# A change to a kernel

A Trainium2 kernel in raw Bass. Each change is traced through the code before it is run; then its result is given, and at the end why.

## The inputs

From the reference program:

~~~python
kernel_name = 'mk_perceiver_d2_seqx_r8_da69f1'
~~~

The reference program's inputs, by name, type and shape:

~~~text
x: float32 [2, 128, 128]
ctx_1024: float32 [2, 2048, 128]
mask_Bx1xSxS2_ff0: float32 [2, 1, 128, 2048]
L0_xattn_wq: float32 [128, 16, 8]
L0_xattn_wk: float32 [128, 16, 8]
L0_xattn_wv: float32 [128, 16, 8]
L0_xattn_wo: float32 [16, 8, 128]
L0_attn_W_dq: float32 [64, 128]
L0_attn_W_uq: float32 [128, 64]
L0_attn_W_dkv: float32 [64, 128]
L0_attn_W_uk: float32 [128, 64]
L0_attn_W_uv: float32 [128, 64]
L0_attn_W_o: float32 [128, 128]
L0_ffn_W: float32 [8, 128, 128]
L0_ffn_b: float32 [8, 128]
L0_ffn_logits: float32 [8]
L0_ffn_u: float32 [8]
L1_xattn_Wq: float32 [128, 128]
L1_xattn_Wk: float32 [128, 128]
L1_xattn_Wv: float32 [128, 128]
L1_xattn_Wo: float32 [128, 128]
L1_xattn_bo: float32 [128]
L1_attn_attn_w: float32 [384, 128]
L1_attn_attn_b: float32 [384]
L1_attn_out_w: float32 [128, 128]
L1_attn_out_b: float32 [128]
L1_ffn_router_weight: float32 [16, 128]
L1_ffn_e_bias: float32 [16]
L1_ffn_gate_w: float32 [16, 64, 128]
L1_ffn_up_w: float32 [16, 64, 128]
L1_ffn_down_w: float32 [16, 128, 64]
L1_ffn_sh_gate_w: float32 [128, 128]
L1_ffn_sh_up_w: float32 [128, 128]
L1_ffn_sh_down_w: float32 [128, 128]
~~~

## The kernel

This version passes the check below. Parts that the changes do not touch are left out, as marked.

~~~python
from contextlib import ExitStack
import numpy as np
import concourse.bass as bass
from concourse import mybir
F32 = mybir.dt.float32
BF16 = mybir.dt.bfloat16
U16 = mybir.dt.uint16
U32 = mybir.dt.uint32
I32 = mybir.dt.int32
ALU = mybir.AluOpType
ACT = mybir.ActivationFunctionType
AX = mybir.AxisListType
P = 128
B = 2
H = 16
HD = P // H
SK = 2048
NP = H // 2
NN = NP * B
KB = SK // P
PARTS = 3
# ... lines 22 to 25 left out
VW = 17
VP = 32
U = 4
E = 16
FB = E * 64 // P
FB1 = FB + 1
# ... lines 32 to 39 left out
PK_B = dict(wk1=0, wv1=128, wq1=256, wo1=384, w_oT=512, w_uv=640, w_uk=704, aq=768, ak=896, av=1024,
            aoT=1152, router=1280, hmask=1296, sel_o=1312, bq=1330, bk=1331)
PK_B_W = 1332
PK_C = dict(w_dq=0, w_uqT=128, w_dkv=256)
PK_C_W = 384
PK_R = dict(u=0, logits=8, bo1=16, bv=144, bout=272, ebias=400, ones=416)
# ... lines 46 to 51 stand in the diff
def perceiver_kernel(nc, packA, packB, packC, packR, packM, ffnW, ffnb, mask, ctxT, selq_d, krows_d, rep_d, out):
    with ExitStack() as ctx:
        def sb(name, shape, dt=F32):
            return ctx.enter_context(nc.sbuf_tensor(name, shape, dt))
        sems = {}
        def S(name):
            if name not in sems:
                sems[name] = ctx.enter_context(nc.semaphore(name))
            return sems[name]
        bank = ctx.enter_context(nc.psum_tensor("bank", [P, 8, 512], F32))
        kscr = nc.dram_tensor("k_scratch", (2, B, PARTS, H, HD, SK), BF16, kind="Internal").ap()
        wA = sb("wA", [P, PK_A_W])
        wB = sb("wB", [P, PK_B_W])
        wC = sb("wC", [64, PK_C_W])
        wR = sb("wR", [1, PK_R_W])
        wM = sb("wM", [P, PK_M_W])
        ctxT_s = sb("ctxT_s", [P, B * SK])
        mask_s = sb("mask_s", [P, B, SK])
        selq = sb("selq", [P, PARTS * NP * P], BF16)
        rep = sb("rep", [E, FB * P])
        ident_b = sb("ident_b", [P, P], BF16)
        two_ident = sb("two_ident", [P, 2, P])
        kparts = sb("kparts", [P, PARTS, B * SK], BF16)
        k_rest = [sb(f"k_rest{i}", [P, 512]) for i in range(2)]
        v_all = [sb(f"v_all{l}", [P, NP, B, KB, VW]) for l in range(2)]
        kpair = [sb(f"kpair{i}", [P, SK], BF16) for i in range(U)]
# ... lines 78 to 90 left out
        oT = sb("oT", [P, B * P])
        x = wA[:, 0:B * P].rearrange("p (b d) -> p b d", b=B)
# ... lines 93 to 99 stand in the diff
        xn = sb("xn", [P, B, P])
        xnT = sb("xnT", [P, B * P])
        qT = sb("qT", [P, B * P])
        kT = sb("kT", [P, B * P])
        kflat = v_all[0][:, :, :, :, :].rearrange("p a b k w -> p (a b k w)")[:, 0:B * H * P]
        kexp = kflat.rearrange("p (b h k) -> p b h k", b=B, h=H)
        s_sb = sb("s_sb", [P, 2 * 4, 512])
        pT = mask_s[:, :, :].rearrange("p b (w n) -> p (b w) n", n=512)
        v9 = sb("v9", [P, B, H, HD + 1])
        s_mx = sb("s_mx", [P, 8, 4])
        s_rec = sb("s_rec", [P, B, H])
# ... lines 111 to 118 left out
        gum = sb("gum", [1, 64])
        gidx = sb("gidx", [1, 8], U32)
# ... lines 121 to 139 left out
        combT = sb("combT", [E, B * P])
        f_t = s_sb[:, :, :].rearrange("p w n -> p (w n)")[:, 0:FB1 * 256].rearrange("p (f t) -> p f t", t=256)
        f_h = kflat[:, 0:FB1 * 256].rearrange("p (f t) -> p f t", t=256)
        f_a = kpair[0][:, :].bitcast(F32)[:, 0:512].rearrange("p (i t) -> p i t", i=2)
        f_c = pT[:, 0:4, :].rearrange("p w (i t) -> p (w i) t", t=256)
        def A_(k, w=P):
            return wA[:, PK_A[k]:PK_A[k] + w]
        def B_(k, w=P):
            return wB[:, PK_B[k]:PK_B[k] + w]
        def C_(k):
            return wC[:, PK_C[k]:PK_C[k] + P]
        def R_(k, w=P):
            return wR[0:1, PK_R[k]:PK_R[k] + w]
        ident = A_("ident")
        ones_row = R_("ones")
        sel_o = B_("sel_o", 18).rearrange("p (a c) -> p a c", a=2)
        WK = [A_("wk0"), B_("wk1")]
# ... lines 157 to 162 stand in the diff
            sp.dma_start(wA[:, :], packA).then_inc(S("in_A"), 16)
# ... lines 164 to 174 stand in the diff
                    for kp in range(PARTS):
                        sp.dma_start(kscr[l, b, kp, :, :, :],
                                     kparts[:, kp, b * SK:(b + 1) * SK]).then_inc(S(f"k_stored{b}"), 16)
            def load_k(l, p, b, u):
                for a in range(2):
                    row = a * HOFF
                    for kp in range(PARTS):
                        times = K_TIMES[kp]
                        src = kscr[l, b, kp, bass.ds(p * 2 + a, 1), :, :].rearrange("h d t -> (h d) t")
                        src = src.unsqueeze(0).to_broadcast([times, HD, SK])
                        sp.dma_start(kpair[u][row:row + times * HD, :], src).then_inc(S(f"k_loaded{u}"), 16)
                        row += times * HD
            def cross_k(l):
                for b in range(B):
                    sp.wait_ge(S(f"k_stored{b}"), 16 * PARTS * (l + 1))
                for n in range(3):
                    if l:
                        sp.wait_ge(S("b_done"), 8 * (NN * l + n - 3))
                    load_k(l, n // B, n % B, n)
                with sp.Fori(0, 3) as i:
                    for u in range(U):
                        sp.wait_ge(S("b_done"), i * 32 + (8 * (NN * l + u) + 1))
                        load_k(l, i * 2 + (u + 3) // 2, (u + 3) % B, (u + 3) % U)
                sp.wait_ge(S("b_done"), 8 * (NN * l + 12))
                load_k(l, NP - 1, 1, 3)
# ... lines 200 to 205 stand in the diff
            sp.dma_start(wsel[:, :], ffnW[bass.ds(idx, 1), :, :]).then_inc(S("in_sel"), 16)
            sp.dma_start(bsel[:, :], ffnb[bass.ds(idx, 1), :]).then_inc(S("in_sel"), 16)
            cross_k(1)
            sp.wait_ge(S("y_ready"), 2)
            sp.dma_start(out.rearrange("b t d -> t b d"), x).then_inc(S("out_done"), 16)
# ... lines 211 to 218 stand in the diff
                    pool.wait_ge(S("v_zero"), 4)
                def one(n, pp, u):
                    pool.wait_ge(S("pv_done"), n * 4 + (C_PV + 4 * NN * l - 4))
                    pool.tensor_copy(vpair[u % 2][:, :, 0:VW], pp).then_inc(S("v_pair"), 1)
                vl = v_all[l][:, :, :, :, :].rearrange("p a b k w -> p (a b k w)")
                with pool.Fori(0, 4) as i:
                    for u in range(U):
                        W = KB * VW
# ... lines 227 to 252 stand in the diff
                        .then_inc(S("krows_in"), 16)
            chain = [0]
            def link(ins):
                chain[0] += 1
                ins.then_inc(S("act_link"), 1)
# ... lines 258 to 281 stand in the diff
                act.wait_ge(S("q_proj"), l + 1)
                copy(q_f[:, :], bank[:, 1, 0:256], SCALE).then_inc(S("q_f"), 1)
                act.wait_ge(S("q_f"), l + 1)
                copy(q_parts[:, 0, :], q_f[:, :]).then_inc(S("q_high"), 1)
            def cross(l):
                g0 = NN * l
                def put_q(dst):
                    copy(dst[0:64, 0:P], bank[0:64, 6, 0:P])
                    return copy(dst[64:P, P:2 * P], bank[64:P, 6, 0:P])
# ... lines 291 to 296 left out
                def take_o(n, u):
                    act.wait_ge(S("pv_done"), n * 4 + (C_PV + 4 * g0))
                    copy(o_sb[(u + 1) % 2][:, :], bank[:, 7, 0:256]).then_inc(S("o_taken"), 1)
                def body(n, u, qm, qe):
                    take_o(n, u)
                    for j in range(8):
# ... lines 303 to 305 left out
                        act.activation(probs[:, j % 4, :], bank[:, 4 + j % 2, :], ACT.Exp) \
# ... lines 307 to 312 left out
                act.wait_ge(S("o_zero"), 1)
# ... lines 314 to 318 left out
                with act.Fori(0, 3) as i:
                    for u in range(U):
                        body(i * U + u, u, True, True)
                for u in range(U):
# ... lines 323 to 326 left out
                copy(oT[:, :], bank[:, 0, 0:256]).then_inc(S("oT"), 1)
            def self_attention(l):
                act.wait_ge(S("v_self"), l + 1)
                copy(v9[:, :, :, 0:HD], bank[:, 3, 0:256].rearrange("p (b h d) -> p b h d", b=B, d=HD)) \
                    .then_inc(S("v9"), 1)
                def s_copy(w):
# ... lines 333 to 351 stand in the diff
            act.wait_ge(S("in_A"), 16)
# ... lines 353 to 362 stand in the diff
            act.wait_ge(S("gum_shift"), 1)
# ... lines 364 to 374 stand in the diff
            self_attention(1)
            norm("n5")
# ... lines 377 to 392 stand in the diff
            def link(ins):
                chain[0] += 1
# ... lines 395 to 402 stand in the diff
                V.memset(m_rows[i][:, :], 0.0).then_inc(S("m_zero"), 1)
                V.memset(v_all[i][:, :, :, :, VW - 1:VW], 1.0).then_inc(S("v_zero"), 1)
            V.memset(o_sb[0][:, :], 1.0)
            V.memset(bank[:, 7, 0:256], 1.0).then_inc(S("o_zero"), 1)
            V.memset(onorm[:, :, :], 0.0).then_inc(S("o_div"), C_DIV)
            V.memset(v9[:, :, :, HD:HD + 1], 1.0).then_inc(S("v9_ones"), 1)
            V.memset(ones_col[:, :], 1.0).then_inc(S("exp_done"), C_EXP)
            V.memset(r_gs[:, :, :], -BIG)
# ... lines 411 to 417 stand in the diff
                for b in range(B):
# ... lines 419 to 424 stand in the diff
                link(V.tensor_scalar(yt[:, :], yt[:, :], -0.5, 1.5, ALU.mult, ALU.add))
                link(V.tensor_tensor(rstd[:, :], yt[:, :], y0[:, :], ALU.mult))
# ... lines 427 to 443 stand in the diff
                link(V.tensor_copy(q_parts[:, 1, :], q_rest[:, :]))
                V.tensor_tensor(q_parts[:, 2, :], q_rest[:, :], q_parts[:, 1, :], ALU.subtract) \
                    .then_inc(S("q_split"), 1)
            def cross(l):
                g0 = NN * l
                def maxima(n, u, w):
                    dve.wait_ge(S("a_done"), n * 4 + (4 * g0 + w + 1))
                    V.tensor_reduce(mx[u % 2][:, w // 2, w % 2:w % 2 + 1],
                                    bank[:, 2 * (w % 2):2 * (w % 2) + 2, :], AX.XY, ALU.max) \
                        .then_inc(S("max_done"), 1)
                def rows(n, u):
                    m3 = m_rows[u % 2][:, :].rearrange("q (a r) -> q a r", a=2)
                    dve.wait_ge(S("max_done"), n * 4 + (4 * g0 + 4))
                    V.tensor_reduce(negm[:, :], mx[u % 2][:, :, :], AX.X, ALU.max, negate=True) \
# ... lines 458 to 461 left out
                    V.tensor_tensor(m3[:, :, HR + 1], negm[:, :], m3[:, :, HR], ALU.subtract) \
                        .then_inc(S("m_rows"), 1)
                def divide(n, u, off, b):
# ... lines 465 to 469 left out
                    V.tensor_tensor(dst, ps[:, :, 0:HD], o_rec[:, :].unsqueeze(2).to_broadcast([P, 2, HD]), ALU.mult) \
# ... lines 471 to 484 left out
                with dve.Fori(0, 3) as i:
                    for u in range(U):
                        body(i * U + u, u, i, True, True)
                for u in range(U):
# ... lines 489 to 491 left out
                for b in range(B):
                    dve.wait_ge(S("o_out"), 2 * l + b + 1)
                    last = V.tensor_tensor(x[:, b, :], bank[:, 1 + b, 0:P], x[:, b, :], ALU.add)
                link(last)
            def self_attention(l):
                qs, ks = (("bq", "bk") if l else (None, None))
                dve.wait_ge(S("q_self"), l + 1)
                if l:
                    V.tensor_scalar(qT[:, :], bank[:, 1, 0:256], B_("bq", 1), SCALE, ALU.add, ALU.mult) \
                        .then_inc(S("qT"), 1)
                    dve.wait_ge(S("k_self"), l + 1)
                    V.tensor_scalar(kT[:, :], bank[:, 2, 0:256], B_("bk", 1), None, ALU.add).then_inc(S("kT"), 1)
                else:
                    V.tensor_scalar(qT[:, :], bank[:, 1, 0:256], SCALE, None, ALU.mult).then_inc(S("qT"), 1)
# ... lines 506 to 530 stand in the diff
                for b in range(B):
                    last = V.tensor_tensor(att[:, b, :].rearrange("p (h d) -> p h d", h=H), o9[:, b, :, 0:HD],
                                           s_rec[:, b, :].unsqueeze(2).to_broadcast([P, H, HD]), ALU.mult)
                last.then_inc(S("att"), 1)
                dve.wait_ge(S("att"), l + 1)
                if l == 0:
                    link(V.tensor_tensor(x[:, :, :], att[:, :, :], x[:, :, :], ALU.add))
                else:
# ... lines 539 to 549 stand in the diff
            V.tensor_copy(v_eff[:, :], bank[0:64, 2, 2 * P:3 * P]).then_inc(S("fold1_c"), 1)
            dve.wait_ge(S("fold2"), 1)
# ... lines 552 to 556 left out
            mflat = mask_s[:, :, :].rearrange("p b t -> p (b t)")
            V.tensor_scalar(v_scratch(s_sb), mflat, 0.0, None, ALU.not_equal, ALU.add, accum_out=flag_f[:, 0:1]) \
# ... lines 559 to 578 stand in the diff
            link(V.tensor_tensor(x[:, :, :], bank[:, 1, 0:256].rearrange("p (b d) -> p b d", b=B), x[:, :, :], ALU.add))
            norm("n3")
            query(1)
            cross(1)
            norm("n4")
            self_attention(1)
            norm("n5")
            dve.wait_ge(S("r_exp"), 1)
            link(V.tensor_scalar(r_e[:, :, :], r_e[:, :, :], 1.0, None, ALU.add))
            link(V.reciprocal(r_sc[:, :, :], r_e[:, :, :]))
            link(V.tensor_tensor(r_scb[:, :, :], r_sc[:, :, :],
                                 bank[:, 1, 64:64 + E].unsqueeze(1).to_broadcast([P, B, E]), ALU.add))
            g4 = r_scb[:, :, :].rearrange("p b (g k) -> p (b g) k", k=4)
            V.tensor_tensor(r_six[:, :, 0:3], g4[:, :, 0:3], g4[:, :, 1:4], ALU.add)
            V.tensor_tensor(r_six[:, :, 3:5], g4[:, :, 0:2], g4[:, :, 2:4], ALU.add)
            link(V.tensor_tensor(r_six[:, :, 5:6], g4[:, :, 0:1], g4[:, :, 3:4], ALU.add))
            link(V.tensor_reduce(r_gs[:, :, 0:4], r_six[:, :, :].rearrange("p (b g) s -> p b g s", b=B), AX.X, ALU.max))
# ... lines 596 to 603 left out
            link(V.tensor_tensor(r_msk[:, :, :].rearrange("p b (g k) -> p b g k", k=4),
                                 r_scb[:, :, :].rearrange("p b (g k) -> p b g k", k=4),
                                 r_gm[:, :, 0:4].unsqueeze(3).to_broadcast([P, B, GROUPS, 4]), ALU.mult))
            link(V.tensor_scalar(r_msk[:, :, :], r_msk[:, :, :], 0.0, None, ALU.add))
# ... lines 608 to 615 left out
            link(V.tensor_tensor(r_mr2[:, :, :], r_mr2[:, :, :], r_sc[:, :, :], ALU.mult))
            link(V.tensor_reduce(r_sum[:, :], r_mr2[:, :, :], AX.X, ALU.add))
            link(V.tensor_scalar(r_sum[:, :], r_sum[:, :], 1e-20, None, ALU.add))
            link(V.reciprocal(r_sum[:, :], r_sum[:, :]))
# ... lines 620 to 631 stand in the diff
        @block.tensor
        def _(pe):
# ... lines 634 to 652 stand in the diff
                    pe.wait_ge(S(f"{ph}_xn"), b + 1)
                    last = T.transpose(bank[:, 0, b * P:(b + 1) * P], xn[:, b, :], ident)
                last.then_inc(S(f"{ph}_xnTp"), 1)
                pe.wait_ge(S(f"{ph}_xnT"), 1)
            def query(l):
                mm(bank[:, 1, 0:256], WQ[l], xnT[:, :]).then_inc(S("q_proj"), 1)
            def cross(l, masked):
                g0 = NN * l
                def put(p_off, b, done, extra=None):
                    for s in range(PARTS):
                        last = mm(bank[:, 6, 0:P], selq[:, bass.ds(p_off + s * NP * P, P)],
                                  q_parts[:, s, b * P:(b + 1) * P], start=(s == 0),
                                  stop=(s == PARTS - 1 and extra is None))
                    if extra is not None:
                        last = mm(bank[:, 6, 0:P], extra, ident_b[:, :], start=False, stop=True)
# ... lines 668 to 673 left out
                def a_unit(n, u, w):
                    if w == 0:
                        pe.wait_ge(S("qm_put"), n + (g0 + 1))
                        pe.wait_ge(S(f"k_loaded{u % U}"), (n - u % U) * 24 + 96 * (g0 // U + 1))
                    if not (isinstance(n, int) and 4 * (n + g0) + w - 1 <= 0):
                        pe.wait_ge(S("max_done"), n * 4 + (4 * g0 + w - 1))
                    for h in range(2):
                        keys = slice((w % 2) * 1024 + h * 512, (w % 2) * 1024 + (h + 1) * 512)
# ... lines 682 to 747 left out
                with pe.Fori(0, 3) as i:
                    for u in range(U):
                        body(i * U + u, u, i, True, True, True)
                for u in range(U):
# ... lines 752 to 754 left out
            def cross_out(l):
# ... lines 756 to 761 left out
                for b in range(B):
                    last = mm(bank[:, 1 + b, 0:P], oT[:, b * P:(b + 1) * P], WO[l], stop=(l == 0))
                    if l:
                        last = mm(bank[:, 1 + b, 0:P], ones_row, R_("bo1"), start=False)
                    last.then_inc(S("o_out"), 1)
            def self_attention(l):
                wq, wk, wv = (B_("aq"), B_("ak"), B_("av")) if l else (w_g[:, :], wk_eff[:, :], wv_eff[:, :])
                mm(bank[:, 1, 0:256], wq, xnT[:, :]).then_inc(S("q_self"), 1)
                mm(bank[:, 2, 0:256], wk, xnT[:, :]).then_inc(S("k_self"), 1)
                for b in range(B):
                    last = mm(bank[:, 3, b * P:(b + 1) * P], xnT[:, b * P:(b + 1) * P], wv, stop=(l == 0))
                    if l:
                        last = mm(bank[:, 3, b * P:(b + 1) * P], ones_row, R_("bv"), start=False)
                last.then_inc(S("v_self"), 1)
# ... lines 776 to 782 stand in the diff
                       kexp[:, b, 4 * g:4 * g + 4, :].rearrange("p h k -> p (h k)")).then_inc(S("s_done"), 1)
                def transposes(w):
                    pe.wait_ge(S("s_exp"), 8 * l + w + 1)
                    if w >= 2:
                        pe.wait_ge(S("p_copied"), 8 * l + w - 1)
                    for h in range(4):
                        last = T.transpose(bank[:, w % 2, h * P:(h + 1) * P], s_sb[:, w, h * P:(h + 1) * P], ident)
                    last.then_inc(S("p_trans"), 1)
                def values(w):
                    b, g = w // 4, w % 4
                    pe.wait_ge(S("p_copied"), 8 * l + w + 1)
                    for h in range(4):
                        hh = 4 * g + h
                        c = (b * H + hh) * (HD + 1)
                        last = mm(bank[:, 2, c:c + HD + 1], pT[:, w, h * P:(h + 1) * P], v9[:, b, hh, :])
                    last.then_inc(S("pv_self"), 1)
# ... lines 799 to 806 stand in the diff
                            pe.wait_ge(S("v9"), l + 1)
                        transposes(w - 4)
# ... lines 809 to 811 left out
                if l:
# ... lines 813 to 817 left out
                    for b in range(B):
                        mm(bank[:, 4, b * P:(b + 1) * P], attT[:, b * P:(b + 1) * P], B_("aoT"), stop=False)
                        last = mm(bank[:, 4, b * P:(b + 1) * P], ones_row, R_("bout"), start=False)
# ... lines 821 to 831 stand in the diff
            mm(bank[:, 2, P:2 * P], C_("w_uqT"), C_("w_dq"))
            mm(bank[0:64, 2, 2 * P:3 * P], B_("w_uv", 64), B_("w_oT")).then_inc(S("fold1"), 1)
            pe.wait_ge(S("fold1_c"), 1)
            mm(bank[:, 3, 0:P], C_("w_dkv"), v_eff[:, :])
            mm(bank[0:64, 3, P:2 * P], B_("w_uk", 64), w_gT[:, :]).then_inc(S("fold2"), 1)
            pe.wait_ge(S("fold2_c"), 1)
            mm(bank[:, 2, 0:P], C_("w_dkv"), k_effT[:, :]).then_inc(S("fold3"), 1)
            pe.wait_ge(S("fold3_c"), 1)
            pe.wait_ge(S("flag_rows"), 1)
            mm(bank[0:1, 3, 0:1], flag_f[:, 0:1], ones_col[:, :]).then_inc(S("flag_sum"), 1)
            pe.wait_ge(S("flag"), 1)
            pe.wait_ge(S("q_split"), 1)
            pe.wait_ge(S("in_selq"), 16)
            pe.wait_ge(S("m_zero"), 2)
            pe.wait_ge(S("v_copied"), 8)
            entries = pe.value_load(flag_i[0:1, 0:1], min_val=0, max_val=P * B * SK)
            with pe.If(entries > 0):
                cross(0, True)
# ... lines 850 to 864 stand in the diff
            cross(1, False)
            cross_out(1)
            norm("n4")
            self_attention(1)
            norm("n5")
            for b in range(B):
                mm(bank[:, 1, b * E:(b + 1) * E], xnT[:, b * P:(b + 1) * P], B_("router", E))
# ... lines 872 to 909 stand in the diff
def constants():
    one = np.uint16(0x3F80)
    selq = np.zeros((P, PARTS, NP, P), np.uint16)
    for h in range(H):
        for s, (_, qp) in enumerate(SLOTS):
            for d in range(HD):
                selq[h * HD + d, qp, h // 2, (h % 2) * HOFF + s * HD + d] = one
# ... lines 917 to 924 left out
    hmask = np.zeros((P, H), np.float32)
    for h in range(H):
        hmask[h * HD:(h + 1) * HD, h] = 1.0
    rep = np.zeros((E, FB * P), np.float32)
    for e in range(E):
        rep[e, e * 64:(e + 1) * 64] = 1.0
    return selq.reshape(P, PARTS * NP * P), krows, sel_o.reshape(P, 18), hmask, rep
def kernel(**inp):
# ... lines 933 to 935 left out
    selq, krows, sel_o, hmask, rep = constants()
# ... lines 937 to 943 left out
    bq, bk, bv = (ab[:, i].reshape(P) for i in range(3))
    packB = np.concatenate([f["L1_xattn_Wk"].T, f["L1_xattn_Wv"].T, f["L1_xattn_Wq"].T, f["L1_xattn_Wo"].T,
# ... lines 946 to 949 left out
    packR = np.concatenate([f["L0_ffn_u"], f["L0_ffn_logits"], f["L1_xattn_bo"], bv, f["L1_attn_out_b"],
                            f["L1_ffn_e_bias"], np.ones(P, np.float32)])[None, :]
    down = np.concatenate([f["L1_ffn_down_w"].transpose(0, 2, 1).reshape(E * 64, P), f["L1_ffn_sh_down_w"].T], axis=0)
    packM = np.concatenate([f["L1_ffn_gate_w"].reshape(E * 64, P).T, f["L1_ffn_sh_gate_w"].T,
# ... lines 954 to 968 left out
~~~

## The check

Each version is built for the chip and then run in the instruction-level simulator with its race detector on. The run must end, and the outputs must be finite and agree with the reference within bounds. A version can fail by a data race, a semaphore race, a deadlock, NaN or inf, wrong values, a read of memory that it has not written, or a refusal by the build. The simulator fills memory that was never written with NaN and refuses most reads of bytes that still belong to an earlier tile.

## Change 1, to the kernel above

~~~diff
--- before.py
+++ after.py
@@ -46,6 +46,7 @@
 PK_R_W = 544
 PK_M = dict(gate=0, up=1152, down=2304)
 PK_M_W = 3456
+SA_PREP = {0: 3, 1: 4, 3: 5, 4: 6, 6: 7}
 C_EXP = 4
 C_PV = 16
 C_DIV = 1
@@ -93,7 +94,7 @@
         st = sb("st", [P, B, 6])
         mv = sb("mv", [P, B, 2])
         ve = sb("ve", [P, B])
-        lnv = sb("lnv", [P, B])
+        mhalf = sb("mhalf", [P, B])
         y0 = sb("y0", [P, B])
         yt = sb("yt", [P, B])
         rstd = sb("rstd", [P, B])
@@ -157,6 +158,12 @@
         WV = [A_("wv0"), B_("wv1")]
         WQ = [A_("wq0"), B_("wq1")]
         WO = [A_("wo0"), B_("wo1")]
+        def r_bank(k):
+            return 2 if k % 2 else 7
+        def k_bank(l, c):
+            return 6 if l else 6 + c % 2
+        def v_bank(l, c):
+            return 7 if l else 4 + c % 2
         block = ctx.enter_context(nc.Block())
         @block.sync
         def _(sp):
@@ -164,11 +171,8 @@
             for c in range(4):
                 sp.dma_start(ctxT_s[:, c * 1024:(c + 1) * 1024], ctxT[:, c * 1024:(c + 1) * 1024]) \
                     .then_inc(S(f"in_ctx{c}"), 16)
-            sp.dma_start(wR[:, :], packR).then_inc(S("in_R"), 16)
             for b in range(B):
                 sp.dma_start(mask_s[:, b, :], mask[b, 0, :, :]).then_inc(S("in_mask"), 16)
-            sp.dma_start(wM[:, :], packM).then_inc(S("in_M"), 16)
-            sp.dma_start(rep[:, :], rep_d).then_inc(S("in_M"), 16)
             def store_k(l):
                 for b in range(B):
                     sp.wait_ge(S("k_low"), 8 * l + 4 * b + 4)
@@ -200,6 +204,8 @@
             sp.wait_ge(S("krows_in"), 16 * 2 * U)
             store_k(0)
             cross_k(0)
+            sp.dma_start(wM[:, :], packM).then_inc(S("in_M"), 16)
+            sp.dma_start(rep[:, :], rep_d).then_inc(S("in_M"), 16)
             store_k(1)
             sp.wait_ge(S("idx"), 1)
             idx = sp.value_load(gidx[0:1, 0:1], min_val=0, max_val=7)
@@ -211,8 +217,17 @@
             sp.wait_ge(S("out_done"), 16)
         @block.gpsimd
         def _(pool):
+            pool.memset(mhalf[:, :], -0.5).then_inc(S("mhalf"), 1)
             for i in range(2):
                 pool.memset(vpair[i][:, :, :], 0.0).then_inc(S("v_zero"), 1)
+            def norm(ph):
+                pool.wait_ge(S(f"{ph}_var"), 1)
+                pool.tensor_tensor(y0[:, :], ve[:, :], mhalf[:, :], ALU.pow).then_inc(S(f"{ph}_y0"), 1)
+            def prep_k(l, c):
+                pool.wait_ge(S("k_mid"), 8 * l + c + 1)
+                cols = slice(c * 512, (c + 1) * 512)
+                pool.tensor_tensor(kparts[:, 2, cols], k_rest[c % 2][:, :], kparts[:, 1, cols], ALU.subtract) \
+                    .then_inc(S("k_low"), 1)
             def cross_v(l):
                 pool.wait_ge(S("v_copied"), 8 * (l + 1))
                 if l == 0:
@@ -227,26 +242,43 @@
                         src = vl[:, bass.ds(i * (U * W) + u * W, W)].rearrange("p (k w) -> p k w", w=VW)
                         one(i * U + u, src, u)
             def causal(l):
+                pool.wait_ge(S("kT"), l + 1)
+                pool.tensor_tensor(kexp[:, 1, :, :], kT[:, P:2 * P].unsqueeze(1).to_broadcast([P, H, P]),
+                                   B_("hmask", H).unsqueeze(2).to_broadcast([P, H, P]), ALU.mult) \
+                    .then_inc(S("kexp1"), 1)
                 for w in range(8):
+                    if l == 0 and w in SA_PREP:
+                        prep_k(1, SA_PREP[w])
                     pool.wait_ge(S("s_copied"), 8 * l + w + 1)
                     v = s_sb[:, w, :].rearrange("p (h k) -> p h k", h=4)
                     pool.affine_select(out=v, in_=v, compare_op=ALU.is_ge, fill=(-BIG if l == 0 else -10000.0),
                                        base=0, pattern=[[0, 4], [-1, P]], channel_multiplier=1) \
                         .then_inc(S("s_masked"), 1)
+            pool.wait_ge(S("mhalf"), 1)
+            norm("n0")
+            for c in range(8):
+                prep_k(0, c)
             cross_v(0)
+            norm("n1")
+            for c in range(3):
+                prep_k(1, c)
             causal(0)
+            norm("n2")
+            norm("n3")
             cross_v(1)
+            norm("n4")
             causal(1)
+            norm("n5")
             for f in range(FB):
                 pool.wait_ge(S("f_inner"), f + 1)
                 pool.wait_ge(S("f_weight"), f // 2 + 1)
                 pool.tensor_tensor(f_h[:, f, :], f_h[:, f, :], f_c[:, f, :], ALU.mult).then_inc(S("f_scaled"), 1)
         @block.scalar
         def _(act):
+            act.dma_start(wR[:, :], packR).then_inc(S("in_R"), 16)
+            act.dma_start(selq[:, :].bitcast(U16), selq_d).then_inc(S("in_selq"), 16)
+            act.dma_start(wB[:, :], packB).then_inc(S("in_B"), 16)
             act.dma_start(wC[:, :], packC).then_inc(S("in_C"), 16)
-            act.dma_start(wB[:, :], packB).then_inc(S("in_B"), 16)
-            act.dma_start(selq[:, :].bitcast(U16), selq_d).then_inc(S("in_selq"), 16)
-            act.wait_ge(S("k_zero"), U)
             for i in range(U):
                 for a in range(2):
                     act.dma_start(kpair[i][a * HOFF + HR:(a + 1) * HOFF, :].bitcast(U16), krows_d) \
@@ -258,24 +290,18 @@
                 act.wait_ge(S("act_link"), chain[0])
             def copy(dst, src, scale=1.0):
                 return act.activation(dst, src, ACT.Copy, scale=scale)
-            def prep(l, c):
+            def prep_k(l, c):
                 k = 8 * l + c
                 act.wait_ge(S("k_proj"), k + 1)
                 if l and c % 4 == 0:
                     act.wait_ge(S(f"k_stored{c // 4}"), 16 * PARTS)
-                copy(kparts[:, 0, c * 512:(c + 1) * 512], bank[:, 6, :]).then_inc(S("k_high"), 1)
-                act.wait_ge(S("k_rest1"), k + 1)
-                copy(kparts[:, 1, c * 512:(c + 1) * 512], k_rest[c % 2][:, :]).then_inc(S("k_mid"), 1)
-                act.wait_ge(S("v_proj"), k + 1)
+                copy(kparts[:, 0, c * 512:(c + 1) * 512], bank[:, k_bank(l, c), :]).then_inc(S("k_high"), 1)
+            def prep_v(l, c):
+                act.wait_ge(S("v_proj"), 8 * l + c + 1)
                 b, kb = c // 4, (c % 4) * 4
-                for i in range(4):
-                    last = copy(v_all[l][:, :, b, kb + i, 0:16],
-                                bank[:, 7, i * P:(i + 1) * P].rearrange("p (a w) -> p a w", a=NP))
-                last.then_inc(S("v_copied"), 1)
+                copy(v_all[l][:, :, b, kb:kb + 4, 0:16].rearrange("p a k w -> p k a w"),
+                     bank[:, v_bank(l, c), :].rearrange("p (k a w) -> p k a w", k=4, a=NP)).then_inc(S("v_copied"), 1)
             def norm(ph):
-                act.wait_ge(S(f"{ph}_var"), 1)
-                link(act.activation(lnv[:, :], ve[:, :], ACT.Ln))
-                act.activation(y0[:, :], lnv[:, :], ACT.Exp, scale=-0.5).then_inc(S(f"{ph}_y0"), 1)
                 act.wait_ge(S(f"{ph}_xnTp"), 1)
                 copy(xnT[:, :], bank[:, 0, 0:256]).then_inc(S(f"{ph}_xnT"), 1)
             def query(l):
@@ -333,19 +359,20 @@
                     act.wait_ge(S("s_done"), 8 * l + w + 1)
                     copy(s_sb[:, w, :], bank[:, 4 + w % 2, :]).then_inc(S("s_copied"), 1)
                 def s_exp(w):
-                    act.wait_ge(S("s_max"), 8 * l + w + 1)
-                    for h in range(4):
-                        last = act.activation(s_sb[:, w, h * P:(h + 1) * P], s_sb[:, w, h * P:(h + 1) * P],
-                                              ACT.Exp, bias=s_mx[:, w, h:h + 1])
-                    last.then_inc(S("s_exp"), 1)
-                for w in range(8 + 3):
+                    act.wait_ge(S("s_sub"), 8 * l + w + 1)
+                    act.activation(s_sb[:, w, :], s_sb[:, w, :], ACT.Exp).then_inc(S("s_exp"), 1)
+                def p_copy(w):
+                    act.wait_ge(S("p_trans"), 8 * l + w + 1)
+                    copy(pT[:, w, :], bank[:, w % 2, :]).then_inc(S("p_copied"), 1)
+                for w in range(8 + 6):
+                    if l == 0 and w in SA_PREP:
+                        prep_k(1, SA_PREP[w])
                     if w < 8:
                         s_copy(w)
-                    if w >= 3:
+                    if 3 <= w < 11:
                         s_exp(w - 3)
-                    if l == 0:
-                        if w < 8:
-                            prep(1, w)
+                    if w >= 6 and w % 2 == 0:
+                        p_copy(w - 5)
                 if l:
                     act.wait_ge(S("attT_p"), 1)
                     copy(attT[:, :], bank[:, 3, 0:256]).then_inc(S("attT"), 1)
@@ -353,10 +380,6 @@
             copy(ident_b[:, :], ident)
             copy(two_ident[:, 0, :], ident)
             copy(two_ident[:, 1, :], ident).then_inc(S("idents"), 1)
-            norm("n0")
-            query(0)
-            for c in range(8):
-                prep(0, c)
             act.wait_ge(S("in_R"), 16)
             link(act.activation(gum[:, 0:8], R_("u", 8), ACT.Ln))
             act.activation(gum[:, 8:16], gum[:, 0:8], ACT.Ln, scale=-1.0).then_inc(S("gum_ln"), 1)
@@ -364,11 +387,27 @@
             act.activation(gum[:, 24:32], gum[:, 16:24], ACT.Exp).then_inc(S("gum_exp"), 1)
             act.wait_ge(S("gum_sum"), 1)
             act.activation(gum[:, 33:34], gum[:, 32:33], ACT.Ln).then_inc(S("gum_lse"), 1)
+            norm("n0")
+            for c in range(4):
+                prep_k(0, c)
+            query(0)
+            for c in range(4, 8):
+                prep_k(0, c)
+            for c in range(8):
+                prep_v(0, c)
             cross(0)
+            for c in range(3):
+                prep_k(1, c)
             norm("n1")
             self_attention(0)
+            for c in range(3):
+                prep_v(1, c)
             norm("n2")
+            for c in range(3, 6):
+                prep_v(1, c)
             norm("n3")
+            for c in range(6, 8):
+                prep_v(1, c)
             query(1)
             cross(1)
             norm("n4")
@@ -377,16 +416,20 @@
             act.wait_ge(S("r_logits"), 1)
             act.activation(r_e[:, :, :], bank[:, 1, 0:2 * E].rearrange("p (b e) -> p b e", b=B),
                            ACT.Exp, scale=-1.0).then_inc(S("r_exp"), 1)
-            for f in range(FB1):
+            def tanh(f):
                 act.wait_ge(S("f_done"), f + 1)
-                act.activation(f_t[:, f, :], bank[:, 3 + f % 3, 0:256], ACT.Tanh, scale=0.5) \
+                act.activation(f_t[:, f, :], bank[:, 3 + f % 4, 0:256], ACT.Tanh, scale=0.5) \
                     .then_inc(S("f_tanh"), 1)
+            for f in range(4):
+                tanh(f)
             act.wait_ge(S("combT_p"), 1)
             copy(combT[:, :], bank[0:E, 2, 0:256]).then_inc(S("combT"), 1)
-            for f in range(FB // 2):
-                act.wait_ge(S("rep_done"), f + 1)
-                copy(f_c[:, 2 * f:2 * f + 2, :], bank[:, 6 + f % 2, :].rearrange("p (i t) -> p i t", i=2)) \
-                    .then_inc(S("f_weight"), 1)
+            for f in range(4, FB1):
+                tanh(f)
+                if f - 4 < FB // 2:
+                    act.wait_ge(S("rep_done"), f - 3)
+                    copy(f_c[:, 2 * f - 8:2 * f - 6, :], bank[:, r_bank(f - 4), :].rearrange("p (i t) -> p i t", i=2)) \
+                        .then_inc(S("f_weight"), 1)
         @block.vector
         def _(dve):
             chain = [0]
@@ -395,8 +438,6 @@
                 ins.then_inc(S("dve_link"), 1)
                 dve.wait_ge(S("dve_link"), chain[0])
             V = nc.vector
-            for i in range(U):
-                V.memset(kpair[i][:, :].bitcast(U32), 0).then_inc(S("k_zero"), 1)
             for i in range(2):
                 V.memset(q_max[i][:, :], 0.0).then_inc(S("q_zero"), 1)
                 V.memset(q_exp[i][:, :], 0.0).then_inc(S("q_zero"), 1)
@@ -411,7 +452,7 @@
             V.memset(r_top[:, :, :], BIG)
             V.memset(r_top4[:, :, :], BIG).then_inc(S("pv_done"), C_PV)
             dve.wait_ge(S("pv_done"), C_PV)
-            def norm(ph):
+            def norm(ph, between=()):
                 for b in range(B):
                     last = V.bn_stats(st[:, b, :], x[:, b, :])
                 link(last)
@@ -419,6 +460,8 @@
                     last = V.bn_aggr(mv[:, b, :], st[:, b, :])
                 link(last)
                 V.tensor_scalar(ve[:, :], mv[:, :, 1], EPS, None, ALU.add).then_inc(S(f"{ph}_var"), 1)
+                for c in between:
+                    prep_k(1, c)
                 dve.wait_ge(S(f"{ph}_y0"), 1)
                 link(V.tensor_tensor(yt[:, :], y0[:, :], y0[:, :], ALU.mult))
                 link(V.tensor_tensor(yt[:, :], yt[:, :], ve[:, :], ALU.mult))
@@ -427,17 +470,16 @@
                 for b in range(B):
                     V.tensor_scalar(xn[:, b, :], x[:, b, :], mv[:, b, 0:1], rstd[:, b:b + 1],
                                     ALU.subtract, ALU.mult).then_inc(S(f"{ph}_xn"), 1)
-            def prep(l, c):
+            def prep_k(l, c):
                 k = 8 * l + c
                 cols = slice(c * 512, (c + 1) * 512)
                 dve.wait_ge(S("k_high"), k + 1)
                 if k >= 2:
                     dve.wait_ge(S("k_low"), k - 1)
-                V.tensor_tensor(k_rest[c % 2][:, :], bank[:, 6, :], kparts[:, 0, cols], ALU.subtract) \
+                V.tensor_tensor(k_rest[c % 2][:, :], bank[:, k_bank(l, c), :], kparts[:, 0, cols], ALU.subtract) \
                     .then_inc(S("k_rest1"), 1)
-                dve.wait_ge(S("k_mid"), k + 1)
-                V.tensor_tensor(kparts[:, 2, cols], k_rest[c % 2][:, :], kparts[:, 1, cols], ALU.subtract) \
-                    .then_inc(S("k_low"), 1)
+                dve.wait_ge(S("k_rest1"), k + 1)
+                V.tensor_copy(kparts[:, 1, cols], k_rest[c % 2][:, :]).then_inc(S("k_mid"), 1)
             def query(l):
                 dve.wait_ge(S("q_high"), l + 1)
                 link(V.tensor_tensor(q_rest[:, :], q_f[:, :], q_parts[:, 0, :], ALU.subtract))
@@ -506,25 +548,31 @@
                     dve.wait_ge(S("k_self"), l + 1)
                     V.tensor_copy(kT[:, :], bank[:, 2, 0:256]).then_inc(S("kT"), 1)
                 dve.wait_ge(S("kT"), l + 1)
-                for b in range(B):
-                    V.tensor_tensor(kexp[:, b, :, :],
-                                    kT[:, b * P:(b + 1) * P].unsqueeze(1).to_broadcast([P, H, P]),
-                                    B_("hmask", H).unsqueeze(2).to_broadcast([P, H, P]), ALU.mult) \
-                        .then_inc(S("kexp"), 1)
+                for g in range(4):
+                    V.tensor_tensor(kexp[:, 0, 4 * g:4 * g + 4, :],
+                                    kT[:, 0:P].unsqueeze(1).to_broadcast([P, 4, P]),
+                                    B_("hmask", H)[:, 4 * g:4 * g + 4].unsqueeze(2).to_broadcast([P, 4, P]), ALU.mult) \
+                        .then_inc(S("kexp0"), 1)
                 def s_max(w):
                     dve.wait_ge(S("s_masked"), 8 * l + w + 1)
-                    V.tensor_reduce(s_mx[:, w, :], s_sb[:, w, :].rearrange("p (h k) -> p h k", h=4), AX.X, ALU.max,
-                                    negate=True).then_inc(S("s_max"), 1)
+                    V.tensor_reduce(s_mx[:, w, :], s_sb[:, w, :].rearrange("p (h k) -> p h k", h=4), AX.X, ALU.max) \
+                        .then_inc(S("s_max"), 1)
+                def s_sub(w):
+                    dve.wait_ge(S("s_max"), 8 * l + w + 1)
+                    v = s_sb[:, w, :].rearrange("p (h k) -> p h k", h=4)
+                    V.tensor_tensor(v, v, s_mx[:, w, :].unsqueeze(2).to_broadcast([P, 4, P]), ALU.subtract) \
+                        .then_inc(S("s_sub"), 1)
                 def p_copy(w):
                     dve.wait_ge(S("p_trans"), 8 * l + w + 1)
                     V.tensor_copy(pT[:, w, :], bank[:, w % 2, :]).then_inc(S("p_copied"), 1)
                 for w in range(8 + 4):
                     if w < 8:
                         s_max(w)
-                    if w >= 4:
+                        s_sub(w)
+                    if l == 0 and w in SA_PREP:
+                        prep_k(1, SA_PREP[w])
+                    if w >= 4 and w % 2 == 0:
                         p_copy(w - 4)
-                    if l == 0 and w < 8:
-                        prep(1, w)
                 dve.wait_ge(S("pv_self"), 8 * l + 8)
                 o9 = bank[:, 2, 0:B * H * 9].rearrange("p (b h c) -> p b h c", b=B, c=HD + 1)
                 link(V.reciprocal(s_rec[:, :, :], o9[:, :, :, HD]))
@@ -539,11 +587,25 @@
                     dve.wait_ge(S("att_out"), 1)
                     link(V.tensor_tensor(x[:, :, :], bank[:, 4, 0:256].rearrange("p (b d) -> p b d", b=B), x[:, :, :],
                                          ALU.add))
+            dve.wait_ge(S("in_R"), 16)
+            link(V.tensor_reduce(gum[:, 34:35], R_("logits", 8), AX.X, ALU.max))
+            V.tensor_scalar(gum[:, 16:24], R_("logits", 8), gum[:, 34:35], None, ALU.subtract) \
+                .then_inc(S("gum_shift"), 1)
+            dve.wait_ge(S("gum_exp"), 1)
+            V.tensor_reduce(gum[:, 32:33], gum[:, 24:32], AX.X, ALU.add).then_inc(S("gum_sum"), 1)
+            dve.wait_ge(S("gum_lse"), 1)
+            link(V.tensor_scalar(gum[:, 36:44], gum[:, 16:24], gum[:, 33:34], None, ALU.subtract))
+            dve.wait_ge(S("gum_ln"), 1)
+            link(V.tensor_tensor(gum[:, 44:52], gum[:, 36:44], gum[:, 8:16], ALU.subtract))
+            link(V.max(gum[:, 52:60], gum[:, 44:52]))
+            V.max_index(gidx[:, :], gum[:, 52:60], gum[:, 44:52]).then_inc(S("idx"), 1)
             dve.wait_ge(S("in_A"), 16)
             norm("n0")
+            for c in range(4):
+                prep_k(0, c)
             query(0)
-            for c in range(8):
-                prep(0, c)
+            for c in range(4, 8):
+                prep_k(0, c)
             dve.wait_ge(S("fold1"), 1)
             V.tensor_copy(w_g[:, :], bank[:, 2, 0:P])
             V.tensor_copy(w_gT[:, :], bank[:, 2, P:2 * P])
@@ -559,20 +621,8 @@
                 .then_inc(S("flag_rows"), 1)
             dve.wait_ge(S("flag_sum"), 1)
             V.tensor_copy(flag_i[:, :], bank[0:1, 3, 0:1]).then_inc(S("flag"), 1)
-            dve.wait_ge(S("in_R"), 16)
-            link(V.tensor_reduce(gum[:, 34:35], R_("logits", 8), AX.X, ALU.max))
-            V.tensor_scalar(gum[:, 16:24], R_("logits", 8), gum[:, 34:35], None, ALU.subtract) \
-                .then_inc(S("gum_shift"), 1)
-            dve.wait_ge(S("gum_exp"), 1)
-            V.tensor_reduce(gum[:, 32:33], gum[:, 24:32], AX.X, ALU.add).then_inc(S("gum_sum"), 1)
-            dve.wait_ge(S("gum_lse"), 1)
-            link(V.tensor_scalar(gum[:, 36:44], gum[:, 16:24], gum[:, 33:34], None, ALU.subtract))
-            dve.wait_ge(S("gum_ln"), 1)
-            link(V.tensor_tensor(gum[:, 44:52], gum[:, 36:44], gum[:, 8:16], ALU.subtract))
-            link(V.max(gum[:, 52:60], gum[:, 44:52]))
-            V.max_index(gidx[:, :], gum[:, 52:60], gum[:, 44:52]).then_inc(S("idx"), 1)
             cross(0)
-            norm("n1")
+            norm("n1", range(3))
             self_attention(0)
             norm("n2")
             dve.wait_ge(S("ff_out"), 1)
@@ -620,12 +670,18 @@
             link(V.tensor_scalar(r_sum[:, :], r_sum[:, :], ROUTED_SCALE, None, ALU.mult))
             V.tensor_tensor(comb[:, :, :], r_mr2[:, :, :], r_sum[:, :].unsqueeze(2).to_broadcast([P, B, E]),
                             ALU.mult).then_inc(S("comb"), 1)
-            for f in range(FB1):
-                dve.wait_ge(S("f_tanh"), f + 1)
-                gb = bank[:, 3 + f % 3, :]
-                link(V.scalar_tensor_tensor(f_a[:, f % 2, :], f_t[:, f, :], 1.0, gb[:, 0:256], ALU.add, ALU.mult))
-                V.scalar_tensor_tensor(f_h[:, f, :], f_a[:, f % 2, :], 0.5, gb[:, 256:512], ALU.mult, ALU.mult) \
-                    .then_inc(S("f_inner"), 1)
+            for f in range(FB1 + 1):
+                if f < FB1:
+                    dve.wait_ge(S("f_tanh"), f + 1)
+                    if f >= 2:
+                        dve.wait_ge(S("f_inner"), f - 1)
+                    V.scalar_tensor_tensor(f_a[:, f % 2, :], f_t[:, f, :], 1.0, bank[:, 3 + f % 4, 0:256],
+                                           ALU.add, ALU.mult).then_inc(S("f_silu"), 1)
+                if f:
+                    dve.wait_ge(S("f_silu"), f)
+                    V.scalar_tensor_tensor(f_h[:, f - 1, :], f_a[:, (f - 1) % 2, :], 0.5,
+                                           bank[:, 3 + (f - 1) % 4, 256:512], ALU.mult, ALU.mult) \
+                        .then_inc(S("f_inner"), 1)
             for b in range(B):
                 dve.wait_ge(S("down_done"), 1)
                 V.tensor_tensor(x[:, b, :], bank[:, b, 0:P], x[:, b, :], ALU.add).then_inc(S("y_ready"), 1)
@@ -634,19 +690,20 @@
             T = nc.tensor
             def mm(out_, lhsT, rhs, start=True, stop=True, **kw):
                 return T.matmul(out_, lhsT=lhsT, rhs=rhs, start=start, stop=stop, **kw)
-            def prep(l, c):
+            def prep_k(l, c):
                 k = 8 * l + c
                 if l == 0:
                     pe.wait_ge(S(f"in_ctx{c // 2}"), 16)
-                else:
-                    pe.wait_ge(S("in_B"), 16)
-                if k:
-                    pe.wait_ge(S("k_rest1"), k)
-                mm(bank[:, 6, :], WK[l], ctxT_s[:, c * 512:(c + 1) * 512]).then_inc(S("k_proj"), 1)
-                if k:
-                    pe.wait_ge(S("v_copied"), k)
+                if l or c >= 2:
+                    pe.wait_ge(S("k_rest1"), k if l else k - 1)
+                mm(bank[:, k_bank(l, c), :], WK[l], ctxT_s[:, c * 512:(c + 1) * 512]).then_inc(S("k_proj"), 1)
+            def prep_v(l, c):
+                k = 8 * l + c
+                if l or c >= 2:
+                    pe.wait_ge(S("v_copied"), k if l else k - 1)
                 for i in range(4):
-                    last = mm(bank[:, 7, i * P:(i + 1) * P], ctxT_s[:, c * 512 + i * P:c * 512 + (i + 1) * P], WV[l])
+                    last = mm(bank[:, v_bank(l, c), i * P:(i + 1) * P],
+                              ctxT_s[:, c * 512 + i * P:c * 512 + (i + 1) * P], WV[l])
                 last.then_inc(S("v_proj"), 1)
             def norm(ph):
                 for b in range(B):
@@ -776,7 +833,7 @@
                 pe.wait_ge(S("qT"), l + 1)
                 def scores(w):
                     b, g = w // 4, w % 4
-                    pe.wait_ge(S("kexp"), 2 * l + b + 1)
+                    pe.wait_ge(S("kexp1"), l + 1) if b else pe.wait_ge(S("kexp0"), 4 * l + g + 1)
                     if w >= 2:
                         pe.wait_ge(S("s_copied"), 8 * l + w - 1)
                     mm(bank[:, 4 + w % 2, :], qT[:, b * P:(b + 1) * P],
@@ -799,8 +856,8 @@
                 for w in range(8 + 4):
                     if w < 8:
                         scores(w)
-                        if l == 0:
-                            prep(1, w)
+                        if l == 0 and w in SA_PREP:
+                            prep_k(1, SA_PREP[w])
                     if w >= 4:
                         if w == 4:
                             pe.wait_ge(S("kT"), l + 1)
@@ -821,11 +878,15 @@
                     last.then_inc(S("att_out"), 1)
             pe.wait_ge(S("in_A"), 16)
             pe.wait_ge(S("idents"), 1)
+            pe.wait_ge(S("o_zero"), 1)
             norm("n0")
+            for c in range(4):
+                prep_k(0, c)
             query(0)
-            pe.wait_ge(S("o_zero"), 1)
+            for c in range(4, 8):
+                prep_k(0, c)
             for c in range(8):
-                prep(0, c)
+                prep_v(0, c)
             pe.wait_ge(S("in_B"), 16)
             pe.wait_ge(S("in_C"), 16)
             mm(bank[:, 2, 0:P], C_("w_dq"), C_("w_uqT"))
@@ -850,15 +911,23 @@
             with pe.Else():
                 cross(0, False)
             cross_out(0)
+            for c in range(3):
+                prep_k(1, c)
             norm("n1")
             self_attention(0)
+            for c in range(3):
+                prep_v(1, c)
             norm("n2")
             pe.wait_ge(S("in_sel"), 32)
             for b in range(B):
                 mm(bank[:, 1, b * P:(b + 1) * P], xnT[:, b * P:(b + 1) * P], wsel[:, :], stop=False)
                 last = mm(bank[:, 1, b * P:(b + 1) * P], ones_row, bsel[:, :], start=False)
             last.then_inc(S("ff_out"), 1)
+            for c in range(3, 6):
+                prep_v(1, c)
             norm("n3")
+            for c in range(6, 8):
+                prep_v(1, c)
             query(1)
             pe.wait_ge(S("q_split"), 2)
             pe.wait_ge(S("v_copied"), 16)
@@ -872,38 +941,42 @@
             mm(bank[:, 1, 64:64 + E], ones_row, R_("ebias", E)).then_inc(S("r_logits"), 1)
             pe.wait_ge(S("in_M"), 32)
             def inner(f):
-                if f >= 3:
-                    pe.wait_ge(S("f_inner"), f - 2)
-                o = bank[:, 3 + f % 3, :]
+                if f >= 4:
+                    pe.wait_ge(S("f_inner"), f - 3)
+                o = bank[:, 3 + f % 4, :]
                 for k, c in (("gate", 0), ("up", 256)):
                     w = wM[:, PK_M[k] + f * P:PK_M[k] + (f + 1) * P]
                     last = mm(o[:, c:c + 256], w, xnT[:, :])
                 last.then_inc(S("f_done"), 1)
-            for f in range(3):
+            def weights(k):
+                if k >= 2:
+                    pe.wait_ge(S("f_weight"), k - 1)
+                for i in range(2):
+                    last = mm(bank[:, r_bank(k), i * 256:(i + 1) * 256],
+                              rep[:, (2 * k + i) * P:(2 * k + i + 1) * P], combT[:, :])
+                last.then_inc(S("rep_done"), 1)
+            def down(f, first, final):
+                pe.wait_ge(S("f_scaled"), f + 1) if f < FB else pe.wait_ge(S("f_inner"), FB1)
+                for b in range(B):
+                    last = mm(bank[:, b, 0:P], f_h[:, f, b * P:(b + 1) * P],
+                              wM[:, PK_M["down"] + f * P:PK_M["down"] + (f + 1) * P], start=first, stop=final)
+                return last
+            for f in range(4):
                 inner(f)
             pe.wait_ge(S("comb"), 1)
             for b in range(B):
                 last = T.transpose(bank[0:E, 2, b * P:(b + 1) * P], comb[:, b, :], ident)
             last.then_inc(S("combT_p"), 1)
-            for f in range(3, FB1):
+            pe.wait_ge(S("combT"), 1)
+            for f in range(4, FB1):
                 inner(f)
-            pe.wait_ge(S("combT"), 1)
-            for f in range(FB // 2):
-                if f >= 2:
-                    pe.wait_ge(S("f_weight"), f - 1)
-                for i in range(2):
-                    last = mm(bank[:, 6 + f % 2, i * 256:(i + 1) * 256], rep[:, (2 * f + i) * P:(2 * f + i + 1) * P],
-                              combT[:, :])
-                last.then_inc(S("rep_done"), 1)
-            pe.wait_ge(S("f_inner"), FB1)
-            order = [FB] + list(range(FB))
-            for k, f in enumerate(order):
-                if f < FB:
-                    pe.wait_ge(S("f_scaled"), f + 1)
-                for b in range(B):
-                    last = mm(bank[:, b, 0:P], f_h[:, f, b * P:(b + 1) * P],
-                              wM[:, PK_M["down"] + f * P:PK_M["down"] + (f + 1) * P],
-                              start=(k == 0), stop=(k == FB1 - 1))
+                if f - 4 < FB // 2:
+                    weights(f - 4)
+                if f >= 6:
+                    down(f - 6, f == 6, False)
+            for f in range(3, FB):
+                down(f, False, False)
+            last = down(FB, False, True)
             last.then_inc(S("down_done"), 1)
 def v_scratch(t):
     return t[:, :, :].rearrange("p w n -> p (w n)")
~~~

### Trace

1. Hunks in order.
- `SA_PREP = {0: 3, 1: 4, 3: 5, 4: 6, 6: 7}` is new; `lnv` becomes `mhalf`.
- `r_bank`, `k_bank`, `v_bank`: K uses banks 6/7 (l=0) or 6 (l=1), V uses 4/5 or 7, the router weights use 7/2.
- SP: `wR` leaves; `wM` and `rep` go after `cross_k(0)`.
- Pool: gains `mhalf`, `norm`, `prep_k` (inc `k_low`), `kexp1`, and preps inside `causal`.
- Act: DMA order changes, the `k_zero` wait goes, `prep` splits in two, `s_exp` follows `s_sub`, some `p_copy` calls and the FFN loop change.
- DVE: `kpair` memsets go; `prep_k` now produces `k_mid`; `s_sub` and split `kexp0` are new; gum moves to the front.
- PE: `prep_k` and `prep_v` split and move; FFN banks go from three to four.

2. `k_zero` removal. The old memset filled all of `kpair`. Are bytes left unwritten? `krows_d` fills `a * HOFF + HR:(a + 1) * HOFF`, and `load_k` fills `times * HD` rows per part from `a * HOFF`. Whether these reach HR rows rests on `K_TIMES` and `HR`, which are left out. SP waits `krows_in` before its first load. Nothing printed shows a gap.

3. Norm on Pool. `pool.memset(mhalf...)` increments `mhalf`, then Pool waits for it. DVE writes `ve` and increments `{ph}_var`; Pool writes `y0`; DVE waits `{ph}_y0`. The next norm's write of `ve` follows that wait. Ordered. The Trainium skill does not say whether pow is taken on this engine.

4. Gum at the front of DVE. `gum_shift` needs only `in_R`, issued first on Act. Act does `gum_ln`, waits `gum_shift`, gives `gum_exp`, waits `gum_sum`, gives `gum_lse`. DVE waits in the matching order, so this closes. DVE's constant memsets, `o_zero` included, come earlier.

5. `prep_k(0, c)` by hand.
- c=0: PE writes bank 6 with no `k_rest1` wait, after `o_zero`; Act increments `k_high` to 1; DVE increments `k_rest1` to 1 and `k_mid` to 1; Pool waits `k_mid` 1 and increments `k_low` to 1.
- c=2: PE waits `k_rest1` ≥ 1 before reusing bank 6; DVE waits `k_low` ≥ 1 before overwriting `k_rest[0]`.
- c=7: PE waits `k_rest1` ≥ 6; DVE waits `k_low` ≥ 6.
Act's copy of a bank precedes DVE's read through `k_high`, so the two engines do not meet in that bank. `k_low` implies `k_mid` and `k_high`, so the store sees all three parts.

6. `prep_v(0, c)`: banks 4/5; for c=2 PE waits `v_copied` ≥ 1. Before `cross`, PE waits `v_copied` 8. No conflict. Bank 7 now holds K values when the primed `take_o` first reads it. DVE's last bank 7 read against that Act read depends on Act's left-out lines 314 to 318.

7. `prep_k(1, 0..2)` before self-attention. PE waits `k_rest1` ≥ 8, 9, 10. Act first waits `k_stored0` ≥ 48. DVE runs these inside `norm("n1", range(3))`, after `n1_var` is issued, so Pool can serve `y0` and then its preps. For c=2 DVE waits `k_low` ≥ 9, which Pool supplies after its n1 work. No cycle. Afterwards `k_mid` = 8 + 3 = 11.

8. `causal(0)` against DVE's self-attention loop at w=0. Pool first does `kexp1`, then, since 0 is in `SA_PREP`, calls `prep_k(1, 3)`, before `pool.wait_ge(S("s_copied"), ...)`. That prep starts with `pool.wait_ge(S("k_mid"), 8 * l + c + 1)` with l=1, c=3: `k_mid` ≥ 12. Who brings `k_mid` from 11 to 12? Act's old increment was removed; the producer is now DVE's `V.tensor_copy(kparts[:, 1, cols], ...).then_inc(S("k_mid"), 1)` in its own `prep_k(1, 3)`.

9. DVE's order in the same trip is `s_max(w)`, `s_sub(w)`, and only then `prep_k(1, SA_PREP[w])`. `s_max(0)` begins with `dve.wait_ge(S("s_masked"), 8 * l + w + 1)`, with l=0: `s_masked` ≥ 1. The increment of `s_masked` is on Pool's `affine_select`, which follows Pool's `prep_k(1, 3)` in program order. So Pool waits for `k_mid` 12 from DVE, and DVE waits for `s_masked` 1 from Pool.

10. Can anything else break the cycle? `s_masked` has only that `affine_select`, and this is its first trip. Could `k_mid` be primed? The priming increments printed are for `pv_done`, `o_div` and `exp_done`; none touches `k_mid`, and step 7 counts 11 exactly. Does DVE reach `k_mid` 12 elsewhere earlier? The other prep calls are `range(4)`, `range(4, 8)` with l=0 and `range(3)` with l=1: eleven calls. PE and Act are not to blame: PE does `scores(0)` then `prep_k(1, 3)`, Act copies the chunk and then `s_copy(0)`, and both proceed. The engine queues run in order, so neither Pool nor DVE can pass its wait. The old code put `prep(1, w)` on DVE after `s_max` too, but Pool then depended only on `s_copied`.

11. The rest, briefly. Self-attention's `p_copy` split gives Act odd w and DVE even w, both on `p_copied`; it sits past the stall. The FFN pipeline, with `r_bank` sharing 2 and 7 and `f_silu` links, also sits past it. `wB` reads by Pool for `hmask` are ordered through `kT` after PE's `in_B` wait.

12. Weighing. The Pool/DVE cycle at w=0 of the first self-attention is met on every schedule, whatever the data. The unseen `kpair` coverage and bank 7 priming are only possible faults and earlier in time, but printed lines do not support either. The forecast is a run that stops in self-attention of layer 0 with Pool at `k_mid` 12 and DVE at `s_masked` 1.

Verdict before the run: it deadlocks (chance of passing: 3 in 100).

### Result

The version deadlocked.

~~~text
DeadlockException: Deadlock detected!
simulate(): machine quiescent with 12 timeline(s) still parked — deadlock:
  Core 0: DVE waits for PL, PL waits for DVE.
  The program has branches, so an instruction said to be still to come may never run.
  Core 0: DVE is stuck at I-2126 (TensorReduce, kernel.py:558): s_masked (Sem133) is 0 and must be >= 1. PL I-598 (TensorScalarAffineSelect, kernel.py:254) would add 1, but comes 3 instructions after I-596, where PL is stuck; 15 more instructions would add to it.
  Core 0: PL is stuck at I-596 (TensorTensor, kernel.py:229): k_mid (Sem124) is 11 and must be >= 12. DVE I-2133 (TensorCopy, kernel.py:482) would add 1, but comes 4 instructions after I-2126, where DVE is stuck; 4 more instructions would add to it.
  Core 0: PE is stuck at I-4668 (Matmult, kernel.py:692): k_rest1 (Sem206) is 11 and must be >= 12. DVE I-2131 (TensorTensor, kernel.py:479) would add 1, but comes 3 instructions after I-2126, where DVE is stuck; 4 more instructions would add to it.
  Core 0: SP is stuck at I-263 (DMACopy, kernel.py:180): k_low (Sem107) is 11 and must be >= 12. PL I-596 (TensorTensor, kernel.py:229) would add 1, but PL is stuck at it; 4 more instructions would add to it.
  Co
~~~

## Trying a fix

Steps 8 to 10 found the cycle: DVE holds at s_masked 0 of 1, PL at k_mid 11 of 12; PE and SP only follow. Pool must select before prep_k, as DVE does. Also p_copied has two unordered producers: transposes(4) can count copies 0, 1, 3 and miss 2. Chain them.

~~~diff
--- before.py
+++ after.py
@@ -248,6 +248,4 @@
                     .then_inc(S("kexp1"), 1)
                 for w in range(8):
-                    if l == 0 and w in SA_PREP:
-                        prep_k(1, SA_PREP[w])
                     pool.wait_ge(S("s_copied"), 8 * l + w + 1)
                     v = s_sb[:, w, :].rearrange("p (h k) -> p h k", h=4)
@@ -255,4 +253,6 @@
                                        base=0, pattern=[[0, 4], [-1, P]], channel_multiplier=1) \
                         .then_inc(S("s_masked"), 1)
+                    if l == 0 and w in SA_PREP:
+                        prep_k(1, SA_PREP[w])
             pool.wait_ge(S("mhalf"), 1)
             norm("n0")
@@ -364,4 +364,5 @@
                 def p_copy(w):
                     act.wait_ge(S("p_trans"), 8 * l + w + 1)
+                    act.wait_ge(S("p_copied"), 8 * l + w)
                     copy(pT[:, w, :], bank[:, w % 2, :]).then_inc(S("p_copied"), 1)
                 for w in range(8 + 6):
@@ -565,4 +566,6 @@
                 def p_copy(w):
                     dve.wait_ge(S("p_trans"), 8 * l + w + 1)
+                    if w:
+                        dve.wait_ge(S("p_copied"), 8 * l + w)
                     V.tensor_copy(pT[:, w, :], bank[:, w % 2, :]).then_inc(S("p_copied"), 1)
                 for w in range(8 + 4):
~~~

Pool now gives s_masked for trip w before it waits for that trip's k_mid, so DVE reaches its prep_k. The later k_low waits, 11 to 14, are met by earlier trips. The p_copied chain alternates DVE and Act: each copy waits for the one before, whose engine needs nothing later, so no new cycle appears. What remains is code past the old stall, the V preps and the FFN pipeline, which this version has never run. Passing is likelier than not. Chance of passing: 77 in 100.

The patched version passed the check.

The run confirms the Pool reorder (not run on a chip): it cures the deadlock and keeps the preps interleaved. Of "Pool must select before prep_k": DVE's `prep_k` above `s_max(w)` would do too. Of "11 to 14, are met by earlier trips": `k_low` 11 is reached before the loop. The `p_copied` waits give up overlap between copies of DVE and Act; no run tested them alone, and left-out lines 809 to 811 may bear on their need.

## Why change 1 failed

The rule comes from the code's semaphores and the Trainium skill's TensorE page, which gives the queues of VectorE and GpSimd as strict FIFO: an engine cannot pass a wait to reach the increment that would release its partner. Before the change Pool's `causal` loop waited only for `s_copied`, which Act gives, and `k_mid` was Act's; nothing on Pool waited for DVE in that loop. The skill's hang guide names unsatisfiable semaphore waits as a cause of kernel hangs. A chip would therefore hang too (not run).

The trace in hindsight. The forecast was right, and steps 8 to 10 decided it and hold. Steps 2 and 6 rested on left-out lines (`K_TIMES`, `HR`, Act's lines before its loop), and step 3 left pow on Pool open. The failing run reached the first self-attention without complaint about any of the three, and the patched version passed; this shows nothing about pow on a chip. Step 11 noted that Act and DVE both increment `p_copied` and took it no further. The failing run stops before those calls and the patched version orders them, so neither run settles whether the unordered increments would have failed.

To carry over. When a stage of a helper moves to another engine and is placed inside a loop, compare its place on both engines: a wait put ahead of an increment closes a cycle if the producing engine waits for that increment before it gives the one awaited.
